# Causal attention block followed by two windowed-attention transformer layers

A Trainium2 kernel in raw Bass, and a series of changes to it. Each change is traced through the code, then its result is given.

The kernel takes 16 sequences of 512 tokens as eight pairs. Each pass of `emit` runs up to 16 slots on every engine's queue, working on one pair's windowed layers while it prepares the causal attention of later pairs. In the causal stage TensorE forms scores from operands split into three bf16 parts, the Vector engine takes row maxima, and GpSimd splits those maxima. The sync queue lays the split maxima beside the queries, and TensorE forms the transposed scores again with the maxima added for the Scalar engine's `ACT.Exp`. Counting semaphores order every engine and transfer, and `past` replaces a target at or below zero by the start-up wait on `made`.

## The inputs

The reference program's inputs, by name, type and shape:

~~~text
L0_attn_x: float32 [16, 512, 128]
L0_attn_wq: float32 [128, 128]
L0_attn_wk: float32 [128, 128]
L0_attn_wv: float32 [128, 128]
L0_attn_wo: float32 [128, 128]
L0_ffn_wqkv: float32 [2, 128, 1536]
L0_ffn_q_scale: float32 [2, 64]
L0_ffn_k_scale: float32 [2, 64]
L0_ffn_wo: float32 [2, 512, 128]
L0_ffn_ln_g: float32 [2, 128]
L0_ffn_ln_b: float32 [2, 128]
L0_ffn_w1: float32 [2, 128, 682]
L0_ffn_b1: float32 [2, 682]
L0_ffn_w2: float32 [2, 341, 128]
L0_ffn_b2: float32 [2, 128]
~~~

## The kernel

This version passes the check below. Parts that the changes do not touch are left out, as marked.

~~~python
from contextlib import ExitStack
import numpy as np
import concourse.bass as bass
from concourse import mybir
ALU = mybir.AluOpType
ACT = mybir.ActivationFunctionType
AX = mybir.AxisListType
F32 = mybir.dt.float32
BF16 = mybir.dt.bfloat16
P = 128
B, S, D = 16, 512, 128
NT = S // P
LANES = 2
PAIRS = B // LANES
EPS = 1e-5
H1, E1 = 16, 8
VW = E1 + 1
SPLIT = 3
QK_ROWS = SPLIT * SPLIT * E1
ROWS = QK_ROWS + SPLIT
SEG = {0: (0, 512), 1: (512, 384), 2: (1024, 256), 3: (896, 128)}
CHUNKS = ((0,), (1, 3), (2,))
UNIT = 4
UNITS = LANES * H1 // UNIT
RING = 4
BEHIND = UNIT + 2
PARTS1 = len(CHUNKS)
STEPS = H1 * LANES // 16
AHEAD = 44
SCORES = 1280
SCALE1 = float(1.0 / np.sqrt(E1))
L = 2
H2, E2, WIN = 8, 64, 64
INNER = H2 * E2
PAIR2 = H2 // 2
BLK = P // WIN
WINS = BLK * PAIR2
HALVES = 2
HT = NT // HALVES
HS = HT * P
LAYER_LANES = L * LANES
ITEMS = LAYER_LANES * NT
PIECES = LAYER_LANES * HALVES
VO = E2 + 1
HID = int(D * 4 * 2 / 3)
CH = [(0, 128), (128, 128), (256, HID - 256)]
TAIL = CH[2][1]
NEG = -3.0e38
class Later:
    def __init__(self, i, by):
        self.i, self.by = i, by
    def __mul__(self, n):
        return self.i * n + self.by * n
class Signal:
    def __init__(self, nc, ctx, name, n=1):
        self.sem = [ctx.enter_context(nc.semaphore(f"{name}_{z}")) for z in range(LANES)]
        self.n = n
    def at(self, i, k=1):
        return i * self.n + k
class Count:
    def __init__(self, nc, ctx, name, n):
        self.sem = ctx.enter_context(nc.semaphore(name))
        self.n = n
    def at(self, i, k):
        return i * self.n + k
class Landed:
    def __init__(self, nc, ctx, name, n=1):
        self.sem = ctx.enter_context(nc.semaphore(name))
        self.n = n
    def at(self, i, k):
        return i * (16 * self.n) + 16 * k
    def now(self, i):
        return i * (16 * self.n) + 16 * self.n
def later(i, by):
    return i + by if isinstance(i, int) else Later(i, by)
def lives(i, by):
    return not isinstance(i, int) or 0 <= i + by < PAIRS
def place(m):
    m %= ITEMS
    return m // (NT * LANES), m // NT % LANES, m % NT
def half_of(p):
    p %= PIECES
    return p // (HALVES * LANES), p // HALVES % LANES, p % HALVES
def tile_in(i, m):
    return lives(i, m // ITEMS)
def piece_in(i, p):
    return lives(i, p // PIECES)
def head_in(i, h):
    return lives(i, h // (H1 * LANES))
def unit_in(i, u):
    return lives(i, u // UNITS)
def step_at(s, pos):
    return STEPS * s + pos // PARTS1 + AHEAD, pos % PARTS1
def bodies(eng, emit):
    emit(-2, range(ITEMS))
    emit(-1, range(ITEMS))
    emit(0, range(ITEMS))
    for i in range(1, PAIRS):
        emit(i, range(ITEMS))
    emit(PAIRS, range(4))
def build(nc, t, out):
    with ExitStack() as ctx:
        def sb(name, shape, dt=F32):
            return ctx.enter_context(nc.sbuf_tensor(name, shape, dt))
        def signal(name, n=1):
            return Signal(nc, ctx, name, n)
        def count(name, n):
            return Count(nc, ctx, name, n)
        def landed(name, n=1):
            return [Landed(nc, ctx, f"{name}{z}", n) for z in range(LANES)]
        ident = sb("ident", [P, P])
        identb = sb("identb", [P, P], BF16)
        causal = sb("causal", [P, P], BF16)
        causal_t = sb("causal_t", [P, P], BF16)
        band = sb("band", [P, 2, P], BF16)
        cos1 = sb("cos1", [P, S])
        sin1 = sb("sin1", [P, S])
        w1st = sb("w1st", [P, 6, P])
        rot = sb("rot", [P, L, NT, 2, 2, E2])
# ... lines 120 to 131 left out
        XR = [sb(f"XR{h}", [P, HT, D]) for h in range(HALVES)]
        Z_first = [sb(f"Z_first{z}", [P, NT, D]) for z in range(LANES)]
        Z = [sb(f"Z{z}", [P, NT, D]) for z in range(LANES)]
        XN = [sb(f"XN{n}", [P, HT, D]) for n in range(2)]
        ZT = [sb(f"ZT{z}", [P, S]) for z in range(LANES)]
# ... lines 137 to 155 left out
        QA = [sb(f"QA{n}", [P, UNIT, S], BF16) for n in range(RING)]
        KA = [sb(f"KA{n}", [P, UNIT, S], BF16) for n in range(RING)]
# ... lines 158 to 160 left out
        NMT = sb("NMT", [P, S], BF16)
        PT1 = sb("PT1", [P, UNIT, SCORES])
        U = sb("U", [P, S])
        rec1 = sb("rec1", [P, NT, UNIT])
        MG = sb("MG", [P, NT, P])
        XT = sb("XT", [P, S])
        RAW = [sb(f"RAW{n}", [P, 2 * INNER])[:, :] for n in range(2)]
        SQ = sb("SQ", [P, 2 * INNER])[:, :]
        RC = sb("RC", [P, 2 * INNER])[:, :]
        RS = sb("RS", [P, 2 * INNER])[:, :]
        QN = sb("QN", [P, 2 * INNER])[:, :]
        PX = sb("PX", [P, H2 * P])[:, :]
        PT = sb("PT", [P, 2, PAIR2, P])[:, :, :, :]
        ON = sb("ON", [P, INNER])[:, :]
        OT = sb("OT", [P, INNER])[:, :]
        QT = sb("QT", [P, PAIR2, P])[:, :, :]
        KT = sb("KT", [P, PAIR2, 2 * P])[:, :, :]
        V_odd = sb("V_odd", [P, H2, VO])
        V_even = [sb(f"V_even{n}", [P, H2, VO]) for n in range(2)]
        G = sb("G", [P, 3, HS])
        XT_half = sb("XT_half", [P, HS])[:, :]
        ss = sb("ss", [P, 2 * H2])
        inv = sb("inv", [P, 2 * H2])
        nm = sb("nm", [P, H2])
        rec2 = sb("rec2", [P, 2, PAIR2])
        ps = ctx.enter_context(nc.psum_tensor("ps", [P, 8, 512], F32))
        qk_ps = ps[:, 0:2, :].rearrange("p w c -> p (w c)")
        sc_ps = ps[:, 2:4, :].rearrange("p b c -> p (b c)")
        out_ps = ps[:, 2:4, 0:PAIR2 * VO].rearrange("p g (h e) -> p g h e", e=VO)
        q_ps, k_ps, m_ps, a_ps = ps[:, 0, :], ps[:, 1, :], ps[:, 4, :], ps[:, 7, :]
        def for_max(i, x):
            return ps[:, 3 if isinstance(i, int) and i < 0 and x % 2 else 5, :]
        def for_exp(i, x):
            return ps[:, 2 if isinstance(i, int) and i < 0 and x % 2 else 6, :]
        def before_in_bank(i, x):
            return x - 1 if isinstance(i, int) and i < 0 else x
        parts_dram = [nc.dram_tensor(f"parts{z}", (2, SPLIT * E1, H1 * S), BF16, kind="Internal").ap()
                      for z in range(LANES)]
        x1_dram = nc.dram_tensor("x1_kept", (B, S, D), F32, kind="Internal").ap()
        first_consts = ctx.enter_context(nc.semaphore("first_consts"))
        consts = ctx.enter_context(nc.semaphore("consts"))
        made = ctx.enter_context(nc.semaphore("made"))
        tables = ctx.enter_context(nc.semaphore("tables"))
# ... lines 204 to 300 left out
        N_FIRST, N_CONST = 4, 10 + L * 7
        N_MADE = LANES + 9
        def past(sem, value):
            return (made, N_MADE) if isinstance(value, int) and value <= 0 else (sem, value)
        block = ctx.enter_context(nc.Block())
        @block.sync
        def _(sp):
# ... lines 308 to 327 left out
            for l in range(L):
                for c, (c0, w) in enumerate(CH):
                    sp.dma_start(w2[0:w, l, c, :], t["w2"][l, c0:c0 + w, :]).then_inc(consts, 16)
                sp.dma_start(w2[TAIL:TAIL + 1, l, 2, :], t["b2"][l:l + 1, :]).then_inc(consts, 16)
                sp.dma_start(rot[:, l, :, :, :, :], t["rot"]).then_inc(consts, 16)
                for n in range(2):
                    sp.dma_start(scl[:, l, n, :],
                                 t["scl"][l:l + 1, 2 * n, :].to_broadcast([P, E2])).then_inc(consts, 16)
            sp.dma_start(G[TAIL:TAIL + 1, 2, :], t["one_row"]).then_inc(consts, 16)
            def body(i, slots):
                def row(by, n, k):
                    return (i + by) * n + k if isinstance(i, int) else sp.snap(i * n + (by * n + k))
                def load_next(by, z):
                    sp.dma_start(X_next[:, :, :], x_rows[row(by, LANES, z)]).then_inc(x_next_in[z].sem, 16)
                def load_first(by, z):
                    sp.dma_start(X1[:, :, :], x_rows[row(by, LANES, z)]).then_inc(x_in[z].sem, 16)
                def keep_first(by, z):
                    sp.wait_ge(*past(x1_ready.sem[z], x1_ready.at(later(i, by), 1)))
                    sp.dma_start(kept_rows[row(by, LANES, z)], X1[:, :, :]).then_inc(x1_out[z].sem, 16)
# ... lines 347 to 354 left out
                def store(by, z, w):
                    sp.wait_ge(*past(parts.sem[z], parts.at(later(i, by), w + 1)))
                    sp.dma_start(parts_dram[z][w].rearrange("(a p) (h s) -> (p h) a s", a=SPLIT, h=H1),
                                 qkp[:, w, :, :]).then_inc(stored[w][z].sem, 16)
                def lay_out(u):
                    z, h0, e = u % UNITS // (UNITS // LANES), u * UNIT % H1, u % RING
                    cols = slice(h0 * S, (h0 + UNIT) * S)
                    for w in range(2):
                        if h0 == 0:
                            sp.wait_ge(*past(stored[w][z].sem, stored[w][z].now(later(i, u // UNITS))))
                        for a in range(SPLIT):
# ... lines 366 to 370 left out
                            else:
                                src = parts_dram[z][1][:, cols]
                                dst = KA[e][r0:r0 + SPLIT * E1, :, :]
                            sp.dma_start(dst, src).then_inc(laid[e].sem, 16)
                def move_values(m):
                    sp.wait_ge(*past(v_ready.sem, v_ready.at(i, m + 1)))
                    for n, rows in enumerate((slice(0, WIN), slice(WIN, P))):
                        sp.dma_start(V_even[(m + n) % 2][rows, :, :], V_odd[rows, :, :]).then_inc(v_moved.sem, 16)
                def shift_tokens(m):
                    l, z, tt = place(m)
                    dst = XN[m // HT % 2][:, m % HT, D // 2:D]
                    sp.wait_ge(*past(z_acc.sem, z_acc.at(i, m + 1)))
                    sp.dma_start(dst[1:P, :], Z[z][0:P - 1, tt, D // 2:D]).then_inc(shifted.sem, 16)
                    first = Z[z][P - 1:P, tt - 1, D // 2:D] if tt else ident[0:1, D // 2:D]
                    sp.dma_start(dst[0:1, :], first).then_inc(shifted.sem, 16)
                def lay_maxima(u):
                    h0, e = u * UNIT % H1, u % RING
                    sp.wait_ge(*past(nmt_ready.sem, nmt_ready.at(i, u + 1)))
                    for a in range(SPLIT):
                        sp.dma_start(QA[e][QK_ROWS + a:QK_ROWS + a + 1, :, :],
                                     NMT[a * H1 + h0:a * H1 + h0 + UNIT, :]).then_inc(nm_laid[e].sem, 16)
                for s in slots:
                    if s == 1 and lives(i, -1):
# ... lines 394 to 404 left out
                        if s == 5 + 8 * z and lives(i, 2):
                            store(2, z, 0)
                        if s == 7 + 8 * z and lives(i, 2):
                            store(2, z, 1)
                        if s == 7 + 8 * z and lives(i, 1):
                            keep_first(1, z)
                    if s == 8 and lives(i, 1):
                        sp.wait_ge(*past(ln_out.sem[0], ln_out.at(later(i, 1), 1)))
                        load_first(1, 1)
                    if s in (9, 11) and lives(i, 0):
                        bring_back(0, 0, (s - 9) // 2)
                    if s == 10 and lives(i, 3):
                        sp.wait_ge(*past(next_ln.sem[1], next_ln.at(later(i, 2), 1)))
# ... lines 418 to 433 left out
            for h in range(HALVES):
                sp.wait_ge(y_out[h].sem, 16 * LANES * PAIRS)
        @block.tensor
        def _(pe):
            pe.wait_ge(first_consts, 16 * N_FIRST)
            pe.wait_ge(made, N_MADE)
            def turn(dst, src, n=NT):
                for tt in range(n):
                    last = pe.transpose(dst[:, tt * P:(tt + 1) * P], src(tt), ident[:, :])
                return last
            def next_turn(n, z):
                pe.wait_ge(*past(next_ln.sem[z], next_ln.at(n, 1)))
                turn(a_ps, lambda tt: XN_next[:, tt, :]).then_inc(next_tr.sem[z], 1)
            def next_project(n, z, g):
                if g:
                    pe.wait_ge(*past(roped.sem[z], roped.at(n, g)))
                else:
                    pe.wait_ge(*past(next_xt.sem[z], next_xt.at(n, 1)))
                pe.matmul(a_ps, w1st[:, g, :], XT_next[:, :], start=True, stop=True).then_inc(proj.sem[z], 1)
            def next_values(n, z):
                pe.wait_ge(*past(roped.sem[z], roped.at(n, 4)))
# ... lines 455 to 458 left out
            def body(i, slots):
                def scores_max(h, c):
                    x, e = PARTS1 * h + c, h // UNIT % RING
                    if c == 0 and h % UNIT == 0:
                        pe.wait_ge(*past(laid[e].sem, laid[e].at(i, 2 * SPLIT * (h // UNIT // RING + 1))))
                    pe.wait_ge(*past(maxed.sem, maxed.at(i, before_in_bank(i, x))))
                    dst, base = for_max(i, x), SEG[CHUNKS[c][0]][0]
                    for r in CHUNKS[c]:
                        qt = NT - 1 - r
                        c0, w = SEG[r][0] - base, SEG[r][1]
                        pe.matmul(dst[:, c0:c0 + w], QA[e][0:QK_ROWS, h % UNIT, qt * P:(qt + 1) * P],
                                  KA[e][0:QK_ROWS, h % UNIT, 0:w], start=True, stop=False)
                        last = pe.matmul(dst[:, c0 + w - P:c0 + w], identb[:, :], causal[:, :],
                                         start=False, stop=True)
                    last.then_inc(scored.sem, 1)
                def scores_exp(h, c):
                    x, e = PARTS1 * h + c, h // UNIT % RING
                    if c == 0 and h % UNIT == 0:
                        pe.wait_ge(*past(nm_laid[e].sem, nm_laid[e].at(i, SPLIT * (h // UNIT // RING + 1))))
                    pe.wait_ge(*past(exped.sem, exped.at(i, before_in_bank(i, x))))
                    dst, base = for_exp(i, x), SEG[CHUNKS[c][0]][0]
                    for kt in CHUNKS[c]:
                        c0, w = SEG[kt][0] - base, SEG[kt][1]
                        pe.matmul(dst[:, c0:c0 + w], KA[e][0:ROWS, h % UNIT, kt * P:(kt + 1) * P],
                                  QA[e][0:ROWS, h % UNIT, kt * P:S], start=True, stop=False)
                        last = pe.matmul(dst[:, c0:c0 + P], identb[:, :], causal_t[:, :],
                                         start=False, stop=True)
                    last.then_inc(scored_t.sem, 1)
                def turn_maxima(s, u):
                    pe.wait_ge(*past(nm_parts.sem, nm_parts.at(i, u + 1)))
# ... lines 489 to 500 left out
                    for tt in range(NT):
                        last = pe.transpose(tp[:, tt * P:(tt + 1) * P], nparts[:, tt, :], identb[:, :])
                    last.then_inc(nm_tr.sem, 1)
                def values(s, u):
                    z, h0, k = u % UNITS // (UNITS // LANES), u * UNIT % H1, s // 8
# ... lines 506 to 518 left out
                    for kt in range(NT):
                        c0, w = SEG[kt]
                        for n in range(UNIT):
                            h = h0 + n
                            last = pe.matmul(a_ps[32 * n:32 * (n + 1), kt * P:S], V1[z][:, kt, h * VW:h * VW + 32],
                                             PT1[:, n, c0:c0 + w], start=(kt == 0), stop=(kt == NT - 1))
                    last.then_inc(pv_done.sem, 1)
                def heads_out(u):
                    pe.wait_ge(*past(u_ready.sem, u_ready.at(i, u + 1)))
                    turn(a_ps, lambda tt: U[:, tt * P:(tt + 1) * P]).then_inc(u_tr.sem, 1)
                def attention_step(s, pos):
                    h, c = step_at(s, pos)
                    if s % 2 == 0 and pos == 2 and unit_in(i, s // 2 + 10):
                        turn_maxima(s, s // 2 + 10)
                    if s % 2 and pos == 0 and unit_in(i, (s + 17) // 2):
                        values(s, (s + 17) // 2)
                    if s % 2 and pos == 4 and unit_in(i, (s + 17) // 2):
                        heads_out((s + 17) // 2)
                    if head_in(i, h):
                        scores_max(h, c)
                    if head_in(i, h - BEHIND):
                        scores_exp(h - BEHIND, c)
# ... lines 541 to 546 left out
                def merged_project(z):
                    pe.wait_ge(*past(xt_ready.sem[z], xt_ready.at(later(i, 1), 1)))
                    for tt in range(NT):
                        last = pe.matmul(a_ps[:, tt * P:(tt + 1) * P], XT[:, tt * P:(tt + 1) * P],
                                         w1st[:, 5, :], start=True, stop=True)
                    last.then_inc(wo_done.sem[z], 1)
                def first_turn(z):
                    pe.wait_ge(*past(ln_out.sem[z], ln_out.at(later(i, 1), 1)))
                    turn(a_ps, lambda tt: Z_first[z][:, tt, :]).then_inc(z_first.sem[z], 1)
                def maxima_over(s):
                    if unit_in(i, s // 2 + 10):
                        pe.wait_ge(*past(nmt_ready.sem, nmt_ready.at(i, s // 2 + 11)))
                def heads_over(s):
                    if unit_in(i, (s + 17) // 2):
                        pe.wait_ge(*past(mg_ready.sem, mg_ready.at(i, (s + 17) // 2 + 1)))
                def project_qk(m):
                    l, z, tt = place(m)
                    pe.wait_ge(*past(zt_ready.sem[z], zt_ready.at(later(i, m // ITEMS), 1 if l == 0 else 2 + tt // HT)))
                    pe.wait_ge(*past(v_ready.sem, v_ready.at(i, m - 2)))
                    pe.wait_ge(*past(kt_ready.sem, kt_ready.at(i, m - 2)))
                    pe.wait_ge(*past(raw_ready.sem, raw_ready.at(i, m)))
                    for w in range(2):
                        mm = pe.matmul(ps[:, w, :], ZT[z][:, tt * P:(tt + 1) * P],
                                       wqkv[:, l, w * INNER:(w + 1) * INNER], start=True, stop=True)
                    mm.then_inc(qk_mm.sem, 1)
# ... lines 572 to 604 left out
                def turn_p(m):
                    pe.wait_ge(*past(exp_ready.sem, exp_ready.at(i, m + 1)))
                    for s in range(2):
                        mm = turn(ps[:, 2 + s, :], lambda j: PX[:, (s * PAIR2 + j) * P:(s * PAIR2 + j + 1) * P])
                    mm.then_inc(p_tr.sem, 1)
# ... lines 610 to 635 left out
                def turn_o(m):
                    pe.wait_ge(*past(on_ready.sem, on_ready.at(i, m + 1)))
                    pe.wait_ge(*past(z_acc.sem, z_acc.at(i, m)))
                    mlp_over(m)
                    turn(m_ps, lambda j: ON[:, j * P:(j + 1) * P]).then_inc(o_tr.sem, 1)
                def merge(m):
                    l, z, tt = place(m)
                    pe.wait_ge(*past(ot_ready.sem, ot_ready.at(i, m + 1)))
                    for j in range(PAIR2):
                        mm = pe.matmul(m_ps[:, 0:D], OT[:, j * P:(j + 1) * P], wo2[:, l, j, :],
                                       start=(j == 0), stop=(j == PAIR2 - 1))
                    mm.then_inc(wo_mm.sem, 1)
# ... lines 648 to 688 left out
                for s in slots:
# ... lines 690 to 698 left out
                        scores(s)
                    attention_step(s, 0)
                    if tile_in(i, s - 1):
                        turn_o(s - 1)
                    if tile_in(i, s + 3):
                        project_qk(s + 3)
                    attention_step(s, 1)
                    if tile_in(i, s - 1):
                        merge(s - 1)
                    attention_step(s, 2)
                    if tile_in(i, s):
                        turn_p(s)
                    if a:
                        half_turn(p, s)
                    if b:
                        ups(p, s)
# ... lines 715 to 765 left out
        def _(v):
            v.wait_ge(first_consts, 16 * N_FIRST)
            v.wait_ge(made, N_MADE)
            def moments(k, z, src, to, counted, meant, done):
                stats, mv, veps = to
                for tt in range(NT):
                    ins = v.bn_stats(stats[:, tt, :], src[:, tt, :])
                ins.then_inc(counted.sem[z], 1)
                v.wait_ge(*past(counted.sem[z], counted.at(k, 1)))
                v.tensor_copy(spare[:, 0:1], nhalf[:, 0:1])
                for tt in range(NT):
                    ins = v.bn_aggr(mv[:, tt, :], stats[:, tt, :])
                ins.then_inc(meant.sem[z], 1)
                v.wait_ge(*past(meant.sem[z], meant.at(k, 1)))
                v.tensor_scalar(veps[:, :], mv[:, :, 1], EPS, None, ALU.add).then_inc(done.sem[z], 1)
            def next_moments(n, z):
                v.wait_ge(*past(x_next_in[z].sem, x_next_in[z].now(n)))
                moments(n, z, X_next, (stats_next, mv_next, veps_next), next_stats, next_mean, next_var)
# ... lines 784 to 788 left out
            def next_sin(n, z, w):
# ... lines 790 to 793 left out
                v.wait_ge(*past(roped.sem[z], roped.at(n, 2 * w + 2)))
                v.tensor_tensor(rope_t[:, :], rope_t[:, :], rope_s[:, :], ALU.add).then_inc(rope_sum.sem[z], 1)
            def next_rest(n, z, w):
                v.wait_ge(*past(part_hi.sem[z], part_hi.at(n, w + 1)))
                v.tensor_tensor(rope_s[:, :], rope_t[:, :], qkp[:, w, 0, :], ALU.subtract).then_inc(part_res.sem[z], 1)
            def next_low(n, z, w):
                v.wait_ge(*past(part_mid.sem[z], part_mid.at(n, w + 1)))
                v.tensor_tensor(qkp[:, w, 2, :], rope_s[:, :], qkp[:, w, 1, :],
                                ALU.subtract).then_inc(parts.sem[z], 1)
# ... lines 803 to 810 left out
            def body(i, slots):
                def row_maxima(h, c):
                    x = PARTS1 * h + c
                    v.wait_ge(*past(scored.sem, scored.at(i, x + 1)))
                    base = SEG[CHUNKS[c][0]][0]
                    for r in CHUNKS[c]:
                        c0, w = SEG[r][0] - base, SEG[r][1]
                        ins = v.tensor_reduce(nmax[:, NT - 1 - r, h % H1:h % H1 + 1], for_max(i, x)[:, c0:c0 + w],
                                              AX.X, ALU.max, negate=True)
                    ins.then_inc(maxed.sem, 1)
                def heads_over_sum(u):
                    h0 = u * UNIT % H1
                    v.wait_ge(*past(u_tr.sem, u_tr.at(i, u + 1)))
                    heads = a_ps.rearrange("p (t c e) -> p t c e", t=NT, c=UNIT)
                    v.reciprocal(rec1[:, :, :], heads[:, :, :, E1]).then_inc(rec1_ready.sem, 1)
                    v.wait_ge(*past(rec1_ready.sem, rec1_ready.at(i, u + 1)))
                    dst = MG[:, :, h0 * E1:(h0 + UNIT) * E1].rearrange("p t (c e) -> p t c e", c=UNIT)
                    v.tensor_tensor(dst, heads[:, :, :, 0:E1],
                                    rec1[:, :, :].unsqueeze(3).to_broadcast([P, NT, UNIT, E1]),
                                    ALU.mult).then_inc(mg_ready.sem, 1)
                def attention_step(s, pos):
                    h, c = step_at(s, pos)
                    if head_in(i, h):
                        row_maxima(h, c)
                def add_attention(k, z):
                    flat = X1[:, :, :].rearrange("p t d -> p (t d)")
                    v.wait_ge(*past(x_in[z].sem, x_in[z].now(k)))
                    v.wait_ge(*past(wo_done.sem[z], wo_done.at(k, 1)))
                    v.tensor_tensor(flat, a_ps, flat, ALU.add).then_inc(x1_ready.sem[z], 1)
                    v.wait_ge(*past(x1_ready.sem[z], x1_ready.at(k, 1)))
                    moments(k, z, X1, (stats1, mv1, veps1), ln_stats, ln_mean, ln_var)
                def unit_heads(m):
                    v.wait_ge(*past(added.sem, added.at(i, m + 1)))
                    v.wait_ge(*past(inv_ready.sem, inv_ready.at(i, m + 1)))
                    v.wait_ge(*past(k_tr.sem, k_tr.at(i, m)))
                    v.tensor_tensor(QN.rearrange("p (h e) -> p h e", e=E2), RC.rearrange("p (h e) -> p h e", e=E2),
                                    inv[:, :].unsqueeze(2).to_broadcast([P, 2 * H2, E2]),
                                    ALU.mult).then_inc(qn_ready.sem, 1)
                def maxima(m):
                    blocks = sc_ps.rearrange("p (h c) -> p h c", h=H2)
                    v.wait_ge(*past(s_mm.sem, s_mm.at(i, m + 1)))
                    v.tensor_reduce(nm[:, :], blocks, AX.X, ALU.max, negate=True).then_inc(max_ready.sem, 1)
                    v.wait_ge(*past(max_ready.sem, max_ready.at(i, m + 1)))
                    v.wait_ge(*past(p_tr.sem, p_tr.at(i, m)))
                    v.tensor_tensor(PX.rearrange("p (h c) -> p h c", h=H2), blocks,
                                    nm[:, :].unsqueeze(2).to_broadcast([P, H2, P]),
                                    ALU.add).then_inc(sub_ready.sem, 1)
                def norms(m):
                    v.wait_ge(*past(sq_done.sem, sq_done.at(i, m + 1)))
                    v.wait_ge(*past(inv_ready.sem, inv_ready.at(i, m)))
                    v.tensor_reduce(ss[:, :], SQ.rearrange("p (h e) -> p h e", e=E2), AX.X,
                                    ALU.add).then_inc(ss_sum.sem, 1)
                    v.wait_ge(*past(ss_sum.sem, ss_sum.at(i, m + 1)))
                    v.tensor_scalar(ss[:, :], ss[:, :], 1e-24, None, ALU.max).then_inc(ss_ready.sem, 1)
                def over_sums(m):
                    v.wait_ge(*past(o_mm.sem, o_mm.at(i, m + 1)))
                    v.reciprocal(rec2[:, :, :], out_ps[:, :, :, E2]).then_inc(rec_ready.sem, 1)
                    v.wait_ge(*past(rec_ready.sem, rec_ready.at(i, m + 1)))
                    v.wait_ge(*past(o_tr.sem, o_tr.at(i, m)))
                    v.tensor_tensor(ON.rearrange("p (g h e) -> p g h e", g=2, e=E2), out_ps[:, :, :, 0:E2],
                                    rec2[:, :, :].unsqueeze(3).to_broadcast([P, 2, PAIR2, E2]),
                                    ALU.mult).then_inc(on_ready.sem, 1)
                def add_heads(m):
                    l, z, tt = place(m)
                    src = Z[z] if l else Z_first[z]
                    v.wait_ge(*past(x_tr.sem, x_tr.at(i, m // HT - 1)))
                    v.wait_ge(*past(wo_mm.sem, wo_mm.at(i, m + 1)))
                    v.tensor_tensor(Z[z][:, tt, :], m_ps[:, 0:D], src[:, tt, :], ALU.add).then_inc(z_acc.sem, 1)
                def tokens(m):
                    l, z, tt = place(m)
# ... lines 881 to 886 left out
                def tile_moments(m):
# ... lines 888 to 892 left out
                    v.tensor_scalar(veps[z][:, tt:tt + 1], mv[z][:, tt, 1:2], EPS, None,
                                    ALU.add).then_inc(tile_var.sem, 1)
                def gate_up(p, c):
                    l, z, h = half_of(p)
# ... lines 897 to 901 left out
                    v.scalar_tensor_tensor(out=G[0:w, c, :], in0=m_ps[0:w, n * HS:(n + 1) * HS],
                                           scalar=b1[0:w, l, 0, c:c + 1], in1=G[0:w, c, :],
                                           op0=ALU.add, op1=ALU.mult).then_inc(hid.sem, 1)
                def add_mlp(p):
                    l, z, h = half_of(p)
                    v.wait_ge(*past(down_mm.sem, down_mm.at(i, p + 1)))
                    zh = Z[z][:, h * HT:(h + 1) * HT, :]
                    v.tensor_tensor(zh, m_ps[:, 0:HS].rearrange("p (t d) -> p t d", t=HT), zh,
                                    ALU.add).then_inc(z_out.sem, 1)
                    if l == L - 1:
                        v.wait_ge(*past(x1_back[h].sem, x1_back[h].at(later(i, p // PIECES), z + 1)))
                        v.wait_ge(*past(z_out.sem, z_out.at(i, p + 1)))
                        v.tensor_tensor(XR[h][:, :, :], XR[h][:, :, :], zh, ALU.add).then_inc(fin.sem[h], 1)
                for s in slots:
                    z, one, two = s // 8, later(i, 1), later(i, 2)
# ... lines 917 to 925 left out
                        unit_heads(s + 1)
                    if s % 8 == 4 and lives(i, 2):
                        next_cos(two, z, 1)
                        next_low(two, z, 0)
                    if s % 8 == 6 and lives(i, 2):
                        next_low(two, z, 1)
                    attention_step(s, 1)
                    if tile_in(i, s - 1):
                        add_heads(s - 1)
                    attention_step(s, 2)
                    if s % 8 == 3 and lives(i, 2):
                        next_rest(two, z, 0)
                    if s % 8 == 5 and lives(i, 2):
                        next_rest(two, z, 1)
                    if tile_in(i, s - 1):
                        tokens(s - 1)
# ... lines 942 to 973 left out
        def _(a):
            a.wait_ge(made, N_MADE)
            def next_x_over(n, z):
                a.wait_ge(*past(next_tr.sem[z], next_tr.at(n, 1)))
                a.copy(XT_next[:, :], a_ps).then_inc(next_xt.sem[z], 1)
            def next_high(n, z, w, before):
                a.wait_ge(*past(rope_sum.sem[z], rope_sum.at(n, w + 1)))
                a.wait_ge(*past(stored[w][1 - z].sem, stored[w][1 - z].now(before)))
                a.copy(qkp[:, w, 0, :], rope_t[:, :]).then_inc(part_hi.sem[z], 1)
            def next_middle(n, z, w):
                a.wait_ge(*past(part_res.sem[z], part_res.at(n, w + 1)))
                a.copy(qkp[:, w, 1, :], rope_s[:, :]).then_inc(part_mid.sem[z], 1)
            def next_v_over(n, z):
                a.wait_ge(*past(v1_done.sem[z], v1_done.at(n, 1)))
                a.copy(V1[z][:, :, 0:H1 * VW].rearrange("p t (h e) -> p t h e", h=H1)[:, :, :, 0:E1],
                       a_ps.rearrange("p (t h e) -> p t h e", t=NT, h=H1)).then_inc(v1_ready.sem[z], 1)
            def body(i, slots):
                def maxima_over(u):
# ... lines 992 to 995 left out
                def heads_over(u):
                    a.wait_ge(*past(pv_done.sem, pv_done.at(i, u + 1)))
                    a.copy(U[:, :], a_ps).then_inc(u_ready.sem, 1)
                def head_exp(h, c):
# ... lines 1000 to 1004 left out
                    a.activation(PT1[:, h % UNIT, c0:c0 + w], for_exp(i, x)[:, 0:w], ACT.Exp,
                                 scale=SCALE1).then_inc(exped.sem, 1)
                def attention_step(s, pos):
                    h, c = step_at(s, pos)
                    if s % 2 == 0 and pos == 2 and unit_in(i, s // 2 + 10):
                        maxima_over(s // 2 + 10)
                    if head_in(i, h - BEHIND):
                        head_exp(h - BEHIND, c)
                def merged_over(k, z):
                    a.wait_ge(*past(mg_tr.sem[z], mg_tr.at(k, 1)))
                    a.copy(XT[:, :], a_ps).then_inc(xt_ready.sem[z], 1)
                def turned_over(z, src, c0, n):
                    a.copy(ZT[z][0:64, c0:c0 + n], src[0:64, 0:n])
                    n = min(n, S - 1 - c0)
                    a.copy(ZT[z][64:128, c0 + 1:c0 + 1 + n], src[64:128, 0:n]).then_inc(zt_ready.sem[z], 1)
                def first_over(k, z):
                    a.wait_ge(*past(z_first.sem[z], z_first.at(k, 1)))
                    turned_over(z, a_ps, 0, S)
                def raw_over(m):
                    a.wait_ge(*past(qk_mm.sem, qk_mm.at(i, m + 1)))
                    a.wait_ge(*past(rs_ready.sem, rs_ready.at(i, m - 1)))
                    a.copy(RAW[m % 2], qk_ps).then_inc(raw_ready.sem, 1)
                def squares(m):
                    a.wait_ge(*past(raw_ready.sem, raw_ready.at(i, m + 1)))
                    a.wait_ge(*past(ss_ready.sem, ss_ready.at(i, m)))
                    a.activation(SQ, RAW[m % 2], ACT.Square).then_inc(sq_done.sem, 1)
                def exps(m):
                    a.wait_ge(*past(sub_ready.sem, sub_ready.at(i, m + 1)))
                    a.activation(PX, PX, ACT.Exp).then_inc(exp_ready.sem, 1)
                def p_over(m):
                    a.wait_ge(*past(p_tr.sem, p_tr.at(i, m + 1)))
# ... lines 1036 to 1048 left out
                def v_over(m):
                    heads = q_ps.rearrange("p (h e) -> p h e", h=H2)
                    a.wait_ge(*past(v_mm.sem, v_mm.at(i, m + 1)))
                    a.wait_ge(*past(v_moved.sem, v_moved.at(i, 2 * m)))
                    a.copy(V_odd[:, :, 0:E2], heads).then_inc(v_ready.sem, 1)
                def half_over(p):
                    l, z, h = half_of(p)
# ... lines 1056 to 1124 left out
        def _(g):
# ... lines 1126 to 1133 left out
            g.memset(unit1[:, :], 1.0).then_inc(made, 1)
            g.memset(nhalf[:, :], -0.5).then_inc(made, 1)
            g.wait_ge(made, N_MADE)
            def normalise(dst, src, mv, rstd):
                g.tensor_tensor(pool_spare[:, :], nhalf[:, 0:1], nhalf[:, 0:1], ALU.mult)
                for tt in range(NT):
# ... lines 1140 to 1142 left out
            def next_normalise(n, z):
                g.wait_ge(*past(next_var.sem[z], next_var.at(n, 1)))
                g.tensor_tensor(rstd_next[:, :], veps_next[:, :], nhalf[:, 0:NT], ALU.pow).then_inc(next_rstd.sem[z], 1)
                g.wait_ge(*past(next_rstd.sem[z], next_rstd.at(n, 1)))
                normalise(XN_next, X_next, mv_next, rstd_next).then_inc(next_ln.sem[z], 1)
            def first_normalise(k, z):
                g.wait_ge(*past(ln_var.sem[z], ln_var.at(k, 1)))
                g.tensor_tensor(rstd1[:, :], veps1[:, :], nhalf[:, 0:NT], ALU.pow).then_inc(ln_rstd.sem[z], 1)
                g.wait_ge(*past(x1_out[z].sem, x1_out[z].now(k)))
                g.wait_ge(*past(ln_rstd.sem[z], ln_rstd.at(k, 1)))
                normalise(Z_first[z], X1, mv1, rstd1).then_inc(ln_out.sem[z], 1)
            def body(i, slots):
                def maxima_parts(u):
# ... lines 1156 to 1160 left out
                    g.wait_ge(*past(nm_tr.sem, nm_tr.at(i, u)))
                    g.tensor_tensor(part(0), nmax[:, :, hs], units, ALU.mult).then_inc(nm_high.sem, 1)
                    g.wait_ge(*past(nm_high.sem, nm_high.at(i, u + 1)))
                    g.tensor_tensor(nres[:, :, hs], nmax[:, :, hs], part(0), ALU.subtract).then_inc(nm_rest.sem, 1)
                    g.wait_ge(*past(nm_rest.sem, nm_rest.at(i, u + 1)))
                    g.tensor_tensor(part(1), nres[:, :, hs], units, ALU.mult).then_inc(nm_mid.sem, 1)
                    g.wait_ge(*past(nm_mid.sem, nm_mid.at(i, u + 1)))
                    g.tensor_tensor(part(2), nres[:, :, hs], part(1), ALU.subtract).then_inc(nm_parts.sem, 1)
                def tile_root(m):
                    l, z, tt = place(m)
                    g.wait_ge(*past(tile_var.sem, tile_var.at(i, m + 1)))
                    g.tensor_tensor(rstd[z][:, tt:tt + 1], veps[z][:, tt:tt + 1], nhalf[:, 0:1],
                                    ALU.pow).then_inc(tile_rstd.sem, 1)
                def rotate_by_cos(m):
                    l, z, tt = place(m)
                    heads = "p (w h e) -> p w h e"
                    g.wait_ge(*past(raw_ready.sem, raw_ready.at(i, m + 1)))
                    g.wait_ge(*past(qn_ready.sem, qn_ready.at(i, m)))
                    g.tensor_tensor(RC.rearrange(heads, w=2, h=H2), RAW[m % 2].rearrange(heads, w=2, h=H2),
                                    rot[:, l, tt, 0, :, :].unsqueeze(2).to_broadcast([P, 2, H2, E2]),
                                    ALU.mult).then_inc(rc_ready.sem, 1)
                def rotate_by_sin(m):
                    l, z, tt = place(m)
                    halves = "p (w h t e) -> p w h t e"
                    turned = RS.rearrange(halves, w=2, h=H2, t=2)[:, :, :, ::-1, :]
                    by_half = RAW[m % 2].rearrange(halves, w=2, h=H2, t=2)
                    table = rot[:, l, tt, 1, :, :].rearrange("p w (t e) -> p w t e", t=2)
                    for w in range(2):
                        ins = g.tensor_tensor(turned[:, w, :, :, :], by_half[:, w, :, :, :],
                                              table[:, w, :, :].unsqueeze(1).to_broadcast([P, H2, 2, E2 // 2]),
                                              ALU.mult)
                    ins.then_inc(rs_ready.sem, 1)
                    g.wait_ge(*past(rc_ready.sem, rc_ready.at(i, m + 1)))
                    g.wait_ge(*past(rs_ready.sem, rs_ready.at(i, m + 1)))
                    g.tensor_tensor(RC, RC, RS, ALU.add).then_inc(added.sem, 1)
                def over_norms(m):
                    g.wait_ge(*past(ss_ready.sem, ss_ready.at(i, m + 1)))
                    g.wait_ge(*past(qn_ready.sem, qn_ready.at(i, m)))
                    g.tensor_tensor(inv[:, :], ss[:, :], nhalf[:, :], ALU.pow).then_inc(inv_ready.sem, 1)
                def tile_normalise(m):
                    l, z, tt = place(m)
                    half = D // 2
                    g.wait_ge(*past(tile_rstd.sem, tile_rstd.at(i, m + 1)))
                    g.tensor_tensor(pool_spare[:, :], nhalf[:, 0:1], nhalf[:, 0:1], ALU.mult)
                    xn = XN[m // HT % 2][:, m % HT, :]
                    for c0, src in ((0, Z[z][:, tt, :]), (half, xn)):
                        ins = g.tensor_scalar(xn[:, c0:c0 + half], src[:, c0:c0 + half],
                                              mv[z][:, tt, 0:1], rstd[z][:, tt:tt + 1],
                                              ALU.subtract, ALU.mult)
                    ins.then_inc(ln_ready.sem, 1)
                for s in slots:
                    if isinstance(i, int) and i == -2 and s == 8:
# ... lines 1213 to 1223 left out
                    if tile_in(i, s + 2):
                        rotate_by_sin(s + 2)
                    if tile_in(i, s - 1):
                        tile_root(s - 1)
                    if tile_in(i, s - 1):
                        tile_normalise(s - 1)
                    if s == 7 and lives(i, 1):
                        first_normalise(later(i, 1), 0)
            bodies(g, body)
def constants():
    f = np.float32
    bf = mybir.dt.np(BF16)
    q, k = np.arange(P)[:, None], np.arange(P)[None, :]
    i = q % WIN
    seen, own = (k >= i) & (k <= i + WIN), k >= WIN
    rows = [np.where(q < WIN, np.roll(x, WIN, axis=1), x) for x in (seen, np.where(q < WIN, seen & own, seen))]
    const = {
        "ident": np.eye(P, dtype=f), "identb": np.eye(P, dtype=bf),
        "causal": np.where(k > q, f(NEG), f(0)).astype(bf), "causal_t": np.where(q > k, f(NEG), f(0)).astype(bf),
        "band": np.where(np.stack(rows, 1), f(0), f(NEG)).astype(bf),
        "one_row": np.ones((1, HS), f),
        "ones": np.ones((SPLIT, UNIT * S), bf),
    }
    freqs = (f(1.0) / f(10000.0) ** (np.arange(0, E1, 2, dtype=f) / f(E1))).astype(f)
    angle = np.arange(S, dtype=f)[:, None] * freqs[None, :]
    e = np.arange(P) // H1
    const["cos1"] = np.cos(angle).astype(f)[:, e // 2].T
    const["sin1"] = (np.sin(angle).astype(f)[:, e // 2] * np.where(e % 2, f(1), f(-1))).T
    half = np.arange(0, E2, 2, dtype=f)
    tok = np.arange(S, dtype=f)
    angle = tok[:, None] * (f(1.0) / f(10000.0) ** (half / f(E2)))[None, :]
    angle = np.concatenate([angle, angle], -1)
    base = (half + f(0.4 * E2)) / f(1.4 * E2)
    scale = base[None, :] ** ((tok - S // 2) / f(WIN // 2))[:, None]
    scale = np.concatenate([scale, scale], -1)
    sign = np.where(np.arange(E2) < E2 // 2, f(1), f(-1))
    cos, sin = np.cos(angle), np.sin(angle) * sign
    rot = np.stack([[cos * scale * f(8), cos / scale], [sin * scale * f(8), sin / scale]])
    const["rot"] = rot.reshape(2, 2, NT, P, E2).transpose(3, 2, 0, 1, 4)
    return {n: np.ascontiguousarray(v, v.dtype if v.dtype == bf else f) for n, v in const.items()}
def kernel(**inputs):
# ... lines 1265 to 1268 left out
    def by_width(w, order):
        return w.reshape(H1, E1, D)[:, order].transpose(2, 1, 0).reshape(D, D)
# ... lines 1271 to 1287 left out
    t = {n[3:]: nc.dram_tensor(n, v.shape, mybir.dt.from_np(v.dtype), kind="ExternalInput").ap()
         for n, v in arrays.items()}
    out = nc.dram_tensor("out", (B, S, D), F32, kind="ExternalOutput").ap()
# ... lines 1291 to 1293 left out
~~~

## The check

Each version is built for the chip and then run in the instruction-level simulator with its race detector on. The run must end, and the outputs must be finite and agree with the reference within bounds. A version can fail by a data race (a PSUM bank conflict among them), a semaphore race, a deadlock, NaN or inf, wrong values, a read of memory that it has not written, or a refusal by the build. The simulator fills memory that was never written with NaN and refuses most reads of bytes that still belong to an earlier tile.

## Change 1, to the kernel above

~~~diff
--- before.py
+++ after.py
@@ -110,7 +110,7 @@
             return [Landed(nc, ctx, f"{name}{z}", n) for z in range(LANES)]
         ident = sb("ident", [P, P])
         identb = sb("identb", [P, P], BF16)
-        causal = sb("causal", [P, P], BF16)
+        causal = sb("causal", [P, S], BF16)
         causal_t = sb("causal_t", [P, P], BF16)
         band = sb("band", [P, 2, P], BF16)
         cos1 = sb("cos1", [P, S])
@@ -466,10 +466,8 @@
                     for r in CHUNKS[c]:
                         qt = NT - 1 - r
                         c0, w = SEG[r][0] - base, SEG[r][1]
-                        pe.matmul(dst[:, c0:c0 + w], QA[e][0:QK_ROWS, h % UNIT, qt * P:(qt + 1) * P],
-                                  KA[e][0:QK_ROWS, h % UNIT, 0:w], start=True, stop=False)
-                        last = pe.matmul(dst[:, c0 + w - P:c0 + w], identb[:, :], causal[:, :],
-                                         start=False, stop=True)
+                        last = pe.matmul(dst[:, c0:c0 + w], QA[e][0:QK_ROWS, h % UNIT, qt * P:(qt + 1) * P],
+                                         KA[e][0:QK_ROWS, h % UNIT, 0:w], start=True, stop=True)
                     last.then_inc(scored.sem, 1)
                 def scores_exp(h, c):
                     x, e = PARTS1 * h + c, h // UNIT % RING
@@ -1239,7 +1237,7 @@
     rows = [np.where(q < WIN, np.roll(x, WIN, axis=1), x) for x in (seen, np.where(q < WIN, seen & own, seen))]
     const = {
         "ident": np.eye(P, dtype=f), "identb": np.eye(P, dtype=bf),
-        "causal": np.where(k > q, f(NEG), f(0)).astype(bf), "causal_t": np.where(q > k, f(NEG), f(0)).astype(bf),
+        "causal": np.concatenate([np.zeros((P, S - P)), np.where(k > q, f(NEG), f(0))], 1).astype(bf), "causal_t": np.where(q > k, f(NEG), f(0)).astype(bf),
         "band": np.where(np.stack(rows, 1), f(0), f(NEG)).astype(bf),
         "one_row": np.ones((1, HS), f),
         "ones": np.ones((SPLIT, UNIT * S), bf),
~~~

The change removes the matmul that adds `causal` to the scores in `scores_max`, so `row_maxima` reads unmasked scores, and it widens `causal` to `[P, S]`. Two things are to be checked: whether a maximum taken also over masked keys leaves every row's sum of exponentials in `PT1` usable as a divisor, and whether the load of `causal` fills the widened tile from an array of the same shape.

Each row's maximum is now taken over keys `0:w`, barred keys of the diagonal block included, so the shift is at or above the allowed maximum. `scores_exp` still adds `causal_t`: barred keys give 0, and allowed ones an exponent at or below 0. The shift stands alike in every weight and in the sum at `heads[:, :, :, E1]`, so the division cancels it. With `SCALE1` = 0.354, that sum leaves fp32's normal range only when all allowed scores lie 247 below a barred one. That takes eight-element vectors of length about 11, a root mean square near 4 an element, projected from rows normalised to unit variance. With weights of ordinary size the divisor stays usable.

In chunk `(1, 3)` the two matmuls fill columns 0:384 and 384:512 of one bank. The Trainium skill's PSUM page says a starting matmul clears status bits, not data, so the first result survives.

The array joins 128 x 384 zeros to a 128 x 128 block in bf16, and `v.shape` gives the DRAM tensor 128 x 512, the shape of `[P, S]`. No printed line reads `causal` any more.

Verdict: it passes the check.

Result: the version passed the check.

## Change 2, on top of change 1

~~~diff
--- before.py
+++ after.py
@@ -95,8 +95,10 @@
     emit(-2, range(ITEMS))
     emit(-1, range(ITEMS))
     emit(0, range(ITEMS))
-    for i in range(1, PAIRS):
+    with eng.Fori(1, PAIRS - 2) as i:
         emit(i, range(ITEMS))
+    emit(PAIRS - 2, range(ITEMS))
+    emit(PAIRS - 1, range(ITEMS))
     emit(PAIRS, range(4))
 def build(nc, t, out):
     with ExitStack() as ctx:
@@ -111,6 +113,7 @@
         ident = sb("ident", [P, P])
         identb = sb("identb", [P, P], BF16)
         causal = sb("causal", [P, S], BF16)
+        masked = sb("masked", [P, S], BF16)
         causal_t = sb("causal_t", [P, P], BF16)
         band = sb("band", [P, 2, P], BF16)
         cos1 = sb("cos1", [P, S])
@@ -813,8 +816,9 @@
                     base = SEG[CHUNKS[c][0]][0]
                     for r in CHUNKS[c]:
                         c0, w = SEG[r][0] - base, SEG[r][1]
-                        ins = v.tensor_reduce(nmax[:, NT - 1 - r, h % H1:h % H1 + 1], for_max(i, x)[:, c0:c0 + w],
-                                              AX.X, ALU.max, negate=True)
+                        ins = v.tensor_tensor_reduce(masked[:, 0:w], for_max(i, x)[:, c0:c0 + w],
+                                                     causal[:, S - w:S], -1.0, -NEG, ALU.add, ALU.min,
+                                                     nmax[:, NT - 1 - r, h % H1:h % H1 + 1])
                     ins.then_inc(maxed.sem, 1)
                 def heads_over_sum(u):
                     h0 = u * UNIT % H1
~~~

The change runs pairs from 1 in a hardware loop, with the last two emitted apart, and makes `row_maxima` add `causal` and reduce through `masked`. Two things are to be checked: whether every row that `load_next` and its like address exists on each pass where `lives` sees a register, and whether `tensor_tensor_reduce` leaves in `nmax` the negated maximum over the allowed keys.

`Fori(1, PAIRS - 2)` leaves pairs 6 and 7 to the two later `emit` calls, so the register runs from 1 to 5. The printed `load_first(1, 1)` and `keep_first(1, z)` reach row (5 + 1) * 2 + 1 = 13 of 16. The transfer under `lives(i, 3)` is not printed, so its row stays open. The loop is not what decides, because the fault comes in `emit(-2, range(ITEMS))`, ahead of it.

A barred key sums to about -3e38 and is negated to about 3e38, so `ALU.min` from `-NEG` keeps minus the largest allowed score. `nmax` gets the right value.

The scratch tile breaks. In pass -2 the first head is 64, at slot 10; chunk 0 writes `masked[:, 0:512]` and chunk 1 then writes `masked[:, 0:384]`. `row_maxima` waits only for `scored`. With 96 chunks a pair, TensorE's `maxed` target for chunk 1 is 192 - 192 = 0, which `past` turns into the start-up wait, so `scored` proves nothing about the first reduction. Nothing but Vector's queue order stands between the two writes, and without a wait they are a data race. No printed line reads `masked`, so its contents reach no printed value.

Verdict: it fails with a data race.

Result: the version failed with a data race.

~~~text
RaceCondition: Single-core race (core 0)
WRITE(masked) without proper synchronization with prior op WRITE(masked) which is DVE instruction #39, but this WRITE is only synchronized with DVE instructions through #38.
Prior Instruction I-10939 : DVE TENSOR_TENSOR_REDUCE_ADD_MIN wait:S[scored]>=1 out=[dt.bfloat16@masked_set:[[512, 128], [1, 512]], dt.float32@nmax_set+48:[[64, 128], [1, 1]]] in=[dt.float32@ps_set+2560:[[4096, 128], [1, 512]], dt.bfloat16@causal_set:[[512, 128], [1, 512]], 300000000000000000000000000000000000000, -1] isa_opcode=174 verify=True op_name=TENSOR_TENSOR_REDUCE_ADD_MIN rd1_en=True subdim=0 shape=CustomDveShape.TTSS imm2=0.0 row=1 perf_max=0 stateful=False 
[cut]
~~~

## Change 3, on top of change 1

~~~diff
--- before.py
+++ after.py
@@ -111,6 +111,7 @@
         ident = sb("ident", [P, P])
         identb = sb("identb", [P, P], BF16)
         causal = sb("causal", [P, S], BF16)
+        masked = sb("masked", [P, S], BF16)
         causal_t = sb("causal_t", [P, P], BF16)
         band = sb("band", [P, 2, P], BF16)
         cos1 = sb("cos1", [P, S])
@@ -813,8 +814,9 @@
                     base = SEG[CHUNKS[c][0]][0]
                     for r in CHUNKS[c]:
                         c0, w = SEG[r][0] - base, SEG[r][1]
-                        ins = v.tensor_reduce(nmax[:, NT - 1 - r, h % H1:h % H1 + 1], for_max(i, x)[:, c0:c0 + w],
-                                              AX.X, ALU.max, negate=True)
+                        ins = v.tensor_tensor_reduce(masked[:, 0:w], for_max(i, x)[:, c0:c0 + w],
+                                                     causal[:, S - w:S], -1.0, -NEG, ALU.add, ALU.min,
+                                                     nmax[:, NT - 1 - r, h % H1:h % H1 + 1])
                     ins.then_inc(maxed.sem, 1)
                 def heads_over_sum(u):
                     h0 = u * UNIT % H1
~~~

The change replaces the `tensor_reduce` in `row_maxima` with a `tensor_tensor_reduce` that adds `causal`, writes `masked` and reduces into `nmax`. Two things are to be checked: whether scale -1.0, start value `-NEG` and `ALU.min` over `causal[:, S - w:S]` yield the negated maximum of the allowed scores, and whether the load of `causal` is ordered before the Vector engine's first read of it.

`causal[:, S - w:S]` is w - 128 zero columns followed by the triangular block, which lines up with keys `0:w` of the row tile. Scale -1.0 turns a barred sum into about 3e38, the size of the start value `-NEG`, so `ALU.min` leaves minus the largest allowed score. As for the load, Vector opens with `v.wait_ge(first_consts, 16 * N_FIRST)` and each reduction waits for `scored`; the load's own line is not printed, and it does not decide here.

What decides is the output `masked[:, 0:w]`. Every reduction writes from column 0: 512 columns for chunk 0, then 384 and 128 for chunk `(1, 3)`. `row_maxima` has one wait, on `scored`, and never waits for `maxed`. For the first head of pass -2, `before_in_bank` lets TensorE fill chunk 1's bank without chunk 0's maximum, so `scored` carries no news of that reduction.

Vector's queue alone does not supply the order: the Trainium skill's VectorE page calls the gap between instructions no data-visibility fence. The second write of `masked` therefore races with the first. The contents are never read in the printed code, so the order of the two writes reaches no printed value, but the detector still refuses it.

Verdict: it fails with a data race.

Result: the version failed with a data race.

~~~text
RaceCondition: Single-core race (core 0)
WRITE(masked) without proper synchronization with prior op WRITE(masked) which is DVE instruction #39, but this WRITE is only synchronized with DVE instructions through #38.
Prior Instruction I-20599 : DVE TENSOR_TENSOR_REDUCE_ADD_MIN wait:S[scored]>=1 out=[dt.bfloat16@masked_set:[[512, 128], [1, 512]], dt.float32@nmax_set+48:[[64, 128], [1, 1]]] in=[dt.float32@ps_set+2560:[[4096, 128], [1, 512]], dt.bfloat16@causal_set:[[512, 128], [1, 512]], 300000000000000000000000000000000000000, -1] isa_opcode=174 verify=True op_name=TENSOR_TENSOR_REDUCE_ADD_MIN rd1_en=True subdim=0 shape=CustomDveShape.TTSS imm2=0.0 row=1 perf_max=0 stateful=False 
[cut]
~~~

## Change 4, to the kernel above

~~~diff
--- before.py
+++ after.py
@@ -1026,7 +1026,7 @@
                     a.copy(RAW[m % 2], qk_ps).then_inc(raw_ready.sem, 1)
                 def squares(m):
                     a.wait_ge(*past(raw_ready.sem, raw_ready.at(i, m + 1)))
-                    a.wait_ge(*past(ss_ready.sem, ss_ready.at(i, m)))
+                    a.wait_ge(*past(ss_sum.sem, ss_sum.at(i, m)))
                     a.activation(SQ, RAW[m % 2], ACT.Square).then_inc(sq_done.sem, 1)
                 def exps(m):
                     a.wait_ge(*past(sub_ready.sem, sub_ready.at(i, m + 1)))
~~~

The change makes `squares` wait on `ss_sum` instead of `ss_ready` before it overwrites `SQ`. Two things are to be checked: whether `ss_sum` at count `m` means that the `tensor_reduce` in `norms` has finished reading the previous tile's `SQ`, and whether no other access on the Scalar engine relied on the clamp of `ss` that `ss_ready` reports.

`norms` attaches `ss_sum` to `v.tensor_reduce(ss[:, :], SQ...`, one increment a tile, and its own next wait is `ss_sum.at(i, m + 1)`. Count `m` therefore means that the reduction of tile m - 1 has completed, its read of `SQ` included. Only a `tensor_scalar` from `ss` to `ss` lies between that count and `ss_ready`, and it does not touch `SQ`. The reduction had itself waited for `sq_done` at the same count, so the previous `ACT.Square` had finished as well. `SQ` is free when `squares` writes it.

`squares` reads `RAW[m % 2]` and writes `SQ`; no printed Scalar function names `ss`. The clamped value is used in `over_norms` on GpSimd, which keeps its own wait on `ss_ready` at m + 1 before `ALU.pow`. The next reduction into `ss` still waits for `inv_ready` at `m`, raised by that power, so it cannot overtake the clamp. Because `ss_sum` rises before `ss_ready` within one function, the new wait asks for strictly less and closes no circle.

Verdict: it passes the check.

Result: the version passed the check.
